# A change to a kernel

A Trainium2 kernel in raw Bass for eight cores. Each change is traced through the code before it is run; then its result is given, and at the end why.

## The inputs

From the reference program:

~~~python
kernel_name = 'mk_flamingo_gated_d2_seqx_r4_a01b9a'
~~~

The reference program's inputs, by name, type and shape, before any split over the cores:

~~~text
x: float32 [4, 512, 256]
ctx_1024: float32 [4, 512, 256]
mask_BxS2_bf1: bool [4, 512]
mask_Bx1xSxS2_if1: int32 [4, 1, 512, 512]
g_xattn: float32 [2]
g_ffn: float32 [2]
L0_xattn_Wq: float32 [256, 256]
L0_xattn_bq: float32 [256]
L0_xattn_Wk: float32 [256, 256]
L0_xattn_bk: float32 [256]
L0_xattn_Wv: float32 [256, 256]
L0_xattn_bv: float32 [256]
L0_xattn_Wp: float32 [256, 256]
L0_xattn_bp: float32 [256]
L0_ffn_w1: float32 [1024, 256]
L0_ffn_b1: float32 [1024]
L0_ffn_w2: float32 [256, 1024]
L0_ffn_b2: float32 [256]
L1_xattn_W_q: float32 [256, 256]
L1_xattn_b_q: float32 [256]
L1_xattn_W_k: float32 [256, 256]
L1_xattn_b_k: float32 [256]
L1_xattn_W_v: float32 [256, 256]
L1_xattn_b_v: float32 [256]
L1_xattn_W_o: float32 [256, 256]
L1_xattn_b_o: float32 [256]
L1_ffn_w_router: float32 [8, 256]
L1_ffn_w1_stack: float32 [8, 256, 256]
L1_ffn_w2_stack: float32 [8, 256, 256]
L1_ffn_ws1: float32 [512, 256]
L1_ffn_ws2: float32 [256, 512]
~~~

## The kernel

This version passes the check below. Parts that the changes do not touch are left out, as marked.

~~~python
from contextlib import ExitStack
import numpy as np
import concourse.bass as bass
import concourse.mybir as mybir
F32 = mybir.dt.float32
F32R = mybir.dt.float32r
BF16 = mybir.dt.bfloat16
I32 = mybir.dt.int32
U32 = mybir.dt.uint32
U8 = mybir.dt.uint8
ALU = mybir.AluOpType
ACT = mybir.ActivationFunctionType
AX = mybir.AxisListType
P = 128
CORES = 8
B, S, D = 4, 512, 256
SPLIT = CORES // B
Q = S // SPLIT
QT, KT, CT = Q // P, S // P, D // P
HEADS, HD = 16, 16
STACK = 4 * HD
GROUPS = HEADS // 2
BATCHES, IN_BATCH = 4, 4
SUM_ROWS = 3 * HD
VW = HD + 1
HID = 1024
HT = HID // P
EXPERTS, EF, SF = 8, 256, 512
SHARED = SF // EF
UNITS = SHARED + EXPERTS
UT = EF // P
EPS = 1e-5
BIG = float(2 ** 100)
LOWEST = -3e38
SCALE = HD ** -0.5
PROB_SLOTS = 4
WARM_START = 9
KHI, KLO, QHI, QLO = range(4)
EARLY_UNITS = 4
STAGES = 2
POOL_PAIR = 1
ON_DVE = (("KS", 0, 0, 0), ("KS", 1, 0, 0), ("QS", 0, 0, 1), ("QS", 1, 0, 1))
C_BQ0, C_BK0, C_BQ1, C_BK1 = 0, 2, 4, 6
C_B1, C_ONES, C_G, C_IOTA, C_EXP, C_BV = 8, 16, 17, 21, 29, 31
COLS = 35
R_BO, R_B2 = (0, 1), 2
ORDER = (
# ... lines 48 to 55 left out
    "MAX.0.3.2.0 PV.0.1.3 MAX.0.3.2.1 MAX.0.3.3.0 BV.0 UP.0 SC.0.2.0 MAX.0.3.3.1 SC.0.2.1 M.0.3 SC.0.2.2 ML.0.3 SC.0.2.3 E.0.1 "
    "PV.0.2.0 PV.0.2.1 LD.units1 PV.0.2.2 PV.0.2.3 LW.v SC.0.3.0 UP.1 LW.o OF.0.0 SC.0.3.1 SC.0.3.2 PV.0.3.0 E.0.2 SC.0.3.3 "
    "op.0.1 PV.0.3.1 UP.2 PV.0.3.2 "
    "PV.0.3.3 kp.1.0.0 LD.units2 E.0.3 kp.1.0.1 KH.1.0 OF.0.1 op.0.0 OP.0.0 OP.0.1 N.1 A1 T.1 KS.1.0.0 U0.0 LD.units3 U0.1 "
    "KS.1.0.1 A2 TB "
    "D0.0 kp.1.1.0 D0.1 UP.3 V.1.0 KP.1.1 N.2 v.1.0.0 UP.4 QP.1.0 v.1.0.1 kp.1.1.1 UP.5 T.2 KH.1.1 qp.1.0 qp.1.1 QH.1.0 "
    "QS.1.0.0 QS.1.0.1 QH.1.1 KS.1.1.0 "
    "MAX.1.0.0.0 UP.6 MAX.1.0.0.1 QS.1.1.0 QS.1.1.1 MAX.1.0.1.0 MAX.1.0.1.1 MAX.1.0.2.0 MAX.1.0.2.1 QP.1.1 MAX.1.0.3.0 MAX.1.0.3.1 "
    "KS.1.1.1 MAX.1.1.0.0 M.1.0 v.1.1.0 ML.1.0 v.1.1.1 MAX.1.1.0.1 BV.1 MAX.1.1.1.0 MAX.1.1.1.1 V.1.1 "
    "SC.1.0.0 MAX.1.1.2.0 SC.1.0.1 UP.7 MAX.1.1.2.1 MAX.1.1.3.0 SC.1.0.2 MAX.1.1.3.1 PV.1.0.0 PV.1.0.1 MAX.1.2.0.0 "
    "MAX.1.2.0.1 M.1.1 UP.8 ML.1.1 LD.units4 SC.1.0.3 MAX.1.2.1.0 MAX.1.2.1.1 PV.1.0.2 MAX.1.2.2.0 PV.1.0.3 MAX.1.2.2.1 MAX.1.2.3.0 "
    "SC.1.1.0 UP.9 MAX.1.2.3.1 MAX.1.3.0.0 SC.1.1.1 MAX.1.3.0.1 PV.1.1.0 M.1.2 MAX.1.3.1.0 ML.1.2 PV.1.1.1 MAX.1.3.1.1 MAX.1.3.2.0 "
    "E.1.0 SC.1.1.2 MAX.1.3.2.1 MAX.1.3.3.0 SC.1.1.3 MAX.1.3.3.1 PV.1.1.2 SC.1.2.0 PV.1.1.3 M.1.3 SC.1.2.1 ML.1.3 SC.1.2.2 PV.1.2.0 "
    "SC.1.2.3 PV.1.2.1 E.1.1 SC.1.3.0 PV.1.2.2 SC.1.3.1 PV.1.2.3 SC.1.3.2 OF.1.0 PV.1.3.0 SC.1.3.3 PV.1.3.1 PV.1.3.2 E.1.2 "
    "PV.1.3.3 E.1.3 op.1.0 OF.1.1 op.1.1 OP.1.0 OP.1.1 N.3 T.3 "
    "U1.0 U1.1 U1.2 RT D1.0 U1.3 D1.1 GATE U1.4 D1.2 U1.5 D1.3 U1.6 D1.4 U1.7 D1.5 U1.8 D1.6 U1.9 D1.7 D1.8 D1.9 "
)
def plan_all():
    return [tuple(int(v) if v.isdigit() else v for v in step.split(".")) for step in ORDER.split()]
def regions_of(plan):
    count, uses, turn = {}, {}, {"pair": 0, "single": 0}
    def use(key, region):
        uses[key] = (region, count.get(region, 0))
        count[region] = uses[key][1] + 1
    for e in plan:
        kind = e[0]
        if kind in ("KS", "SC", "U0", "U1") or kind == "kp" and e[3] == 0:
            use(("KP", *e[1:3]) if kind == "kp" else e, "AB"[turn["pair"] % 2])
            turn["pair"] += 1
        elif kind in ("M", "E", "OF", "A1", "A2", "RT", "T", "BV"):
            use(e, "H")
        elif kind == "qp" and e[2] == 1:
            use(("QP", *e[1:3]), "H")
        elif kind in ("MAX", "QS", "op", "D0", "qp") or kind == "D1" and e[1] < UNITS - 1 or kind == "v" and e[3] == 0:
            use((kind.upper(), *e[1:3]) if kind in ("qp", "op", "v") else e, "CD"[turn["single"] % 2])
            turn["single"] += 1
        elif kind == "PV" and e[3] == 0:
            use(("O", e[1], e[2]), "G")
    return uses
def bass_flamingo(nc, d, out):
    ctx = ExitStack()
    with ctx:
        def sb(name, shape, dt=F32, stack=ctx):
            return stack.enter_context(nc.sbuf_tensor(name, shape, dt))
        def sem(name):
            return ctx.enter_context(nc.semaphore(name))
        with ExitStack() as early:
# ... lines 103 to 107 left out
            rope_q = sb("rope_q", [P, 2, 2, Q], F32, early)
            mask8 = sb("mask8", [P, S + KT + QT], U8, early)
            m_key = sb("m_key", [P, S], BF16, early)
            a2_bc = sb("a2_bc", [P, D], F32, early)
# ... lines 112 to 114 left out
        with ExitStack() as early:
            sb("under_signs", [P, 2, CT, HID], F32, early)
            rope_k = sb("rope_k", [P, 2, 2, S], F32, early)
        we_late = sb("units_late", [P, UNITS - EARLY_UNITS, 2, 2, UT * D], F32R)
        we_early = sb("units_early", [P, EARLY_UNITS, 2, 2, UT * D], F32R)
        with ExitStack() as under:
            probs = sb("probs", [P, PROB_SLOTS, 2, 2, Q], F32, under)
        with ExitStack() as under:
            hid0_hi = sb("hid0_hi", [P, HT, Q], F32R, under)
            hid0_lo = sb("hid0_lo", [P, HT, Q], F32R, under)
        hid1 = sb("hid1", [P, 2, 2, UT, Q], F32R)
        raw1 = sb("raw1", [P, 2, UT, Q])
        sq1 = sb("sq1", [P, 2, UT, Q])
        stage = [sb(f"stage{j}", [P, 2048]) for j in range(STAGES)]
        k_op = sb("k_op", [P, GROUPS, S], F32R)
        q_op = sb("q_op", [P, GROUPS, Q], F32R)
        values = sb("values", [P, KT, HEADS, VW])
        w_att = sb("w_att", [P, 4, CT, D])
        ctx_t = sb("ctx_t", [P, CT, S])
        sel = sb("sel", [P, 4, IN_BATCH, P], F32R)
        consts = sb("consts", [P, 2 * P + COLS])
        ident, swap, cols = consts[:, 0:P], consts[:, P:2 * P], consts[:, 2 * P:]
        ident_b = sb("ident_b", [P, P], BF16)
        ones = sb("ones", [P, P])
        rows = sb("rows", [P, 3, D])
        key_bias = sb("key_bias", [P, KT])
        m_add_q = sb("m_add_q", [P, QT, S], BF16)
        m_add_k = sb("m_add_k", [P, KT, Q], BF16)
        x = sb("x_tok", [P, QT, D])
        xn = sb("xn", [P, QT, D])
# ... lines 145 to 171 left out
        hot = sb("hot", [P, 2, EXPERTS])
        gate = sb("gate", [P, QT, UNITS])
        def unit(e):
            return we_early[:, e] if e < EARLY_UNITS else we_late[:, e - EARLY_UNITS]
        ps = ctx.enter_context(nc.psum_tensor("ps", [P, 8, S], F32))
        VIEW = {"A": ps[:, 0:2, :], "B": ps[:, 2:4, :], "C": ps[:, 4, :], "D": ps[:, 5, :],
                "G": ps[:, 6, 0:Q], "H": ps[:, 7, :]}
        region_full = {r: sem(f"region_full_{r}") for r in VIEW}
        region_free = {r: sem(f"region_free_{r}") for r in VIEW}
        plan = plan_all()
        uses = regions_of(plan)
        def wait_full(eng, key):
            eng.wait_ge(region_full[uses[key][0]], uses[key][1] + 1)
        def wait_free(eng, key):
            eng.wait_ge(region_free[uses[key][0]], uses[key][1] + 1)
        def filled(ins, key):
            ins.then_inc(region_full[uses[key][0]], 1)
        def drained(ins, key):
            ins.then_inc(region_free[uses[key][0]], 1)
        def view(key):
            return VIEW[uses[key][0]]
        def unit_rows(e, t):
            return VIEW["HG"[t]][:, 0:D] if e == UNITS - 1 else view(("D1", e))[:, t * D:(t + 1) * D]
        x_in, ctx_in, mask_in = sem("x_in"), sem("ctx_in"), sem("mask_in")
        cols_in, rows_in, rt_in = sem("cols_in"), sem("rows_in"), sem("rt_in")
        tabk_in, tabq_in = sem("tabk_in"), sem("tabq_in")
        w_in = {w: sem(f"w{w}_in") for w in "kqvo"}
        W = {w: j for j, w in enumerate("kqvo")}
        stage_in = [sem(f"stage_in{j}") for j in range(STAGES)]
        stage_free = [sem(f"stage_free{j}") for j in range(STAGES)]
        mrow_in = [sem(f"mrow_in{j}") for j in range(2)]
        out_done = sem("out_done")
        warm_ok, sel_zero, g_zero = sem("warm_ok"), sem("sel_zero"), sem("g_zero")
        sel_ok, v_ones, ident_b_ok = sem("sel_ok"), sem("v_ones"), sem("ident_b_ok")
        tanh_ok, gates_ok, key_ok = sem("tanh_ok"), sem("gates_ok"), sem("key_ok")
        stats_ok = sem("stats_ok")
# ... lines 208 to 211 left out
        qp_ok, qsin_ok = sem("qp_ok"), sem("qsin_ok")
        mhi_ok = sem("mhi_ok")
        pv_done = sem("pv_done")
        signs_ok, sizes_ok, masks_ok = sem("signs_ok"), sem("sizes_ok"), sem("masks_ok")
        thi_ok, tlo_ok = sem("thi_ok"), sem("tlo_ok")
        gelu_ok, h0_hi_ok, h0_ok, h0_pool_ok = (sem(n) for n in ("gelu_ok", "h0_hi_ok", "h0_ok", "h0_pool_ok"))
        u0_half, table_ok = sem("u0_half"), sem("table_ok")
        kcos_ok, qcos_ok = sem("kcos_ok"), sem("qcos_ok")
        unit_ok, unit_hi_ok = sem("unit_ok"), sem("unit_hi_ok")
        last_ok, h1_last_ok = sem("last_ok"), sem("h1_last_ok")
        sq_ok, h1_hi_ok, h1_ok = sem("sq_ok"), sem("h1_hi_ok"), sem("h1_ok")
        diff_ok, exp_ok, gate_done = sem("diff_ok"), sem("exp_ok"), sem("gate_done")
        dve_chain, pool_chain = sem("dve_chain"), sem("pool_chain")
        LOADS = ["w1T", "w2T", "masks"] + [f"units{j}" for j in range(UNITS // 2)]
        def staged(name):
            n = LOADS.index(name)
            return stage[n % STAGES], stage_in[n % STAGES], n
        def stage_count(n):
            return sum(32 if LOADS[m] == "masks" else 16 for m in range(n % STAGES, n + 1, STAGES))
        def wait_staged(eng, name):
            _, s, n = staged(name)
            eng.wait_ge(s, stage_count(n))
        block = ctx.enter_context(nc.Block())
        @block.sync
        def _(sp):
            def load(dst, src, s):
                sp.dma_start(dst, src).then_inc(s, 16)
            def weight(l, w):
                load(w_att[:, W[w]], d[f"l{l}_w{w}"].rearrange("(k p) n -> p k n", p=P), w_in[w])
# ... lines 241 to 269 left out
            for e in plan:
# ... lines 271 to 280 left out
                elif e[0] == "LW":
                    w = e[1]
                    wait_full(sp, {"k": ("KP", 0, 1), "q": ("QP", 0, 1), "v": ("V", 0, 1), "o": ("OP", 0, 1)}[w])
                    weight(1, w)
                elif e[0] == "LD":
# ... lines 286 to 291 left out
        def _(pe):
            def before(key):
                region, n = uses[key]
                if n:
                    pe.wait_ge(region_free[region], n)
                return VIEW[region]
            def keys(l, ft, c):
                key = ("KP", l, ft)
                if c == 0:
                    before(key)
                    pe.wait_ge(ctx_in, 16)
                    pe.wait_ge(w_in["k"], 16 * (l + 1))
                mm = pe.matmul(view(key)[:, 0, :], w_att[:, W["k"], c, ft * P:(ft + 1) * P], ctx_t[:, c, :], start=(c == 0), stop=(c == CT - 1))
                if c == CT - 1:
                    if l:
                        filled(mm, key)
                    else:
                        mm.then_inc(kp_ok, 1)
            def queries(l, ft):
                key = ("QP", l, ft)
                wait_free(pe, ("T", 2 * l))
                before(key)
                pe.wait_ge(w_in["q"], 16 * (l + 1))
                for c in range(CT):
                    mm = pe.matmul(view(key)[:, 0:Q], w_att[:, W["q"], c, ft * P:(ft + 1) * P], xnT[:, c, :], start=(c == 0), stop=(c == CT - 1))
                if l:
                    filled(mm, key)
                else:
                    mm.then_inc(qp_ok, 1)
            def swapped_keys(l, ft):
                pe.wait_ge(cols_in, 16)
                pe.wait_ge(ksin_ok, ft + 1)
                filled(pe.matmul(view(("KP", l, ft))[:, 1, :], swap, rope_k[:, ft, 1, :], start=True, stop=True), ("KP", l, ft))
            def swapped_queries(l, ft):
                pe.wait_ge(cols_in, 16)
                pe.wait_ge(qcos_ok, ft + 1)
                pe.wait_ge(qsin_ok, ft + 1)
                filled(pe.matmul(view(("QP", l, ft))[:, Q:2 * Q], swap, rope_q[:, ft, 1, :], start=True, stop=True), ("QP", l, ft))
            def stack_keys(l, ft, half):
                key = ("KS", l, ft, half)
                o = before(key)
                pe.wait_ge(klo_ok, 2 * l + ft + 1)
                for j in range(2):
                    i = 2 * half + j
                    pe.matmul(o[:, j, :], sel[:, KHI, i, :], k_hi[:, :], start=True, stop=False)
                    mm = pe.matmul(o[:, j, :], sel[:, KLO, i, :], k_lo[:, :], start=False, stop=True)
                filled(mm, key)
            def stack_queries(l, ft, half):
                key = ("QS", l, ft, half)
                o = before(key).rearrange("p (h n) -> p h n", h=2)
                pe.wait_ge(qlo_ok, 2 * l + ft + 1)
                for j in range(2):
                    i = 2 * half + j
                    pe.matmul(o[:, j, :], sel[:, QHI, i, :], q_hi[:, :], start=True, stop=False)
                    mm = pe.matmul(o[:, j, :], sel[:, QLO, i, :], q_lo[:, :], start=False, stop=True)
                filled(mm, key)
            def value_rows(l, half, j):
                key = ("V", l, half)
                if j == 0:
                    before(key)
                    pe.wait_ge(w_in["v"], 16 * (l + 1))
                    pe.wait_ge(ctx_in, 16)
                t = KT // 2 * half + j
                for c in range(CT):
                    mm = pe.matmul(view(key)[:, j * D:(j + 1) * D], ctx_t[:, c, t * P:(t + 1) * P], w_att[:, W["v"], c, :], start=(c == 0), stop=(c == CT - 1))
                if j == KT // 2 - 1:
                    filled(mm, key)
            def head(b, i):
                g, a = divmod(i, 2)
                return slice(STACK * a, STACK * (a + 1)), a, 2 * b + g
            def max_scores(l, b, i, t):
                key = ("MAX", l, b, i, t)
                half, _, g = head(b, i)
                o = before(key)
                if i == 0 and t == 0:
                    wait_free(pe, ("KS", l, b // 2, b % 2))
                    wait_free(pe, ("QS", l, b // 2, b % 2))
                filled(pe.matmul(o, q_op[half, g, t * P:(t + 1) * P], k_op[half, g, :], start=True, stop=True), key)
            def max_rows(l, b):
                o = before(("M", l, b))
                for i in range(IN_BATCH):
                    for t in range(QT):
                        wait_free(pe, ("MAX", l, b, i, t))
                n = IN_BATCH * QT
                filled(pe.transpose(o[0:n, 0:P], max_q[:, l, n * b:n * (b + 1)], ident[:, :]), ("M", l, b))
            def scores(l, b, kt):
                key = ("SC", l, b, kt)
                o = before(key)
                n = BATCHES * l + b
                if l:
                    if b == 0 and kt == 0:
                        pe.wait_ge(masks_ok, 1)
                    for bank in range(2):
                        pe.matmul(o[:, bank, :].rearrange("p (h n) -> p h n", h=2), ident_b[:, :],
                                  m_add_k[:, kt, :].unsqueeze(1).to_broadcast([P, 2, Q]), start=True, stop=False)
                if kt == 0:
                    pe.wait_ge(mrow_in[n % 2], 32 * (n // 2 + 1))
                for i in range(IN_BATCH):
                    half, a, g = head(b, i)
                    mm = pe.matmul(o[:, a, (i // 2) * Q:(i // 2 + 1) * Q], k_op[half, g, kt * P:(kt + 1) * P],
                                   q_op[half, g, :], start=(l == 0), stop=(l == 0 or i >= 2))
                filled(mm, key)
            def weighted_values(l, b, kt):
                s = BATCHES * KT * l + KT * b + kt
                key = ("O", l, b)
                if kt == 0:
                    before(key)
                    pe.wait_ge(v_ones, 1)
                if b == 0 and kt in (0, KT // 2):
                    wait_free(pe, ("V", l, 2 * kt // KT))
                o = view(key)
                wait_free(pe, ("SC", l, b, kt))
                for i in range(IN_BATCH):
                    mm = pe.matmul(o[32 * i:32 * i + VW, :], values[:, kt, IN_BATCH * b + i, :], probs[:, s % PROB_SLOTS, i % 2, i // 2, :],
                                   start=(kt == 0), stop=(kt == KT - 1))
                mm.then_inc(pv_done, 1)
            def transposed(key, src):
                o = before(key)
                for j, a in enumerate(src):
                    mm = pe.transpose(o[:, j * P:(j + 1) * P], a, ident[:, :])
                filled(mm, key)
            def out_rows(l, t, c):
                key = ("OP", l, t)
                if c == 0:
                    before(key)
                    pe.wait_ge(pre_ok, 2 * l + 1)
                    pe.matmul(view(key)[:, 0:D], ident, x[:, t, :], start=True, stop=False)
                wait_free(pe, ("OF", l, c))
                pe.wait_ge(w_in["o"], 16 * (l + 1))
                mm = pe.matmul(view(key)[:, 0:D], o_feat[:, c, t * P:(t + 1) * P], w_att[:, W["o"], c, :], start=False, stop=(c == CT - 1))
                if c == CT - 1:
                    filled(mm, key)
            def up0(j):
                o = before(("U0", j)).rearrange("p b (h n) -> p (b h) n", h=2)
# ... lines 426 to 454 left out
            HI_LO = ((0, 0), (0, 1), (1, 0))
            def up1(e):
# ... lines 457 to 460 left out
                for j, (a, b) in enumerate(((0, 0), (1, 0), (0, 1))):
                    for f in range(UT):
                        for c in range(CT):
                            if e == 0 and f == 0 and c == 0 and b:
                                pe.wait_ge(tlo_ok, 1)
                            mm = pe.matmul(o[:, 0, f * Q:(f + 1) * Q], unit(e)[:, a, 0, c * EF + f * P:c * EF + (f + 1) * P],
                                           (xT_hi, xT_lo)[b][:, c, :], start=(f == 0 and c == 0 and j == 0), stop=(f == UT - 1 and c == CT - 1 and j == 2))
                filled(mm, ("U1", e))
            def down1(e):
                before(("D1", e))
                pe.wait_ge(h1_ok, e + 1)
                for t in range(QT):
                    for f in range(UT):
                        for j, (a, b) in enumerate(HI_LO):
                            mm = pe.matmul(unit_rows(e, t), hid1[:, b, e % 2, f, t * P:(t + 1) * P],
                                           unit(e)[:, a, 1, f * D:(f + 1) * D], start=(f == 0 and j == 0), stop=(f == UT - 1 and j == 2))
                filled(mm, ("D1", e))
            def last_down1():
                e = UNITS - 1
                wait_free(pe, ("RT",))
                pe.wait_ge(h1_hi_ok, UNITS)
                for b in range(2):
                    if b:
                        pe.wait_ge(h1_last_ok, 1)
                    for t in range(QT):
                        for a in range(2 - b):
                            for f in range(UT):
                                mm = pe.matmul(unit_rows(e, t), hid1[:, b, e % 2, f, t * P:(t + 1) * P],
                                               unit(e)[:, a, 1, f * D:(f + 1) * D], start=(b == a == f == 0), stop=(b == 1 and f == UT - 1))
                        if b:
                            mm.then_inc(last_ok, 1)
            def route():
                o = before(("RT",))
                wait_free(pe, ("T", 3))
                pe.wait_ge(rt_in, 16)
                for t in range(QT):
                    for c in range(CT):
                        mm = pe.matmul(o[:, t * EXPERTS:(t + 1) * EXPERTS], xnT[:, c, t * P:(t + 1) * P], w_rt[:, c, :],
                                       start=(c == 0), stop=(c == CT - 1))
                filled(mm, ("RT",))
            def warm(n):
                for _ in range(n):
                    pe.matmul(ps[:, 6, :], junk[:, 0, 0:P], junk[:, 0, :], start=True, stop=True)
            pe.wait_ge(warm_ok, 1)
            pe.wait_ge(g_zero, 1)
            warm(WARM_START)
            for e in plan:
                kind, a = e[0], e[1:]
                if kind == "WM":
                    warm(2)
                elif kind == "kp":
                    keys(*a)
                elif kind == "qp":
                    queries(*a)
                elif kind == "KR":
                    swapped_keys(*a)
                elif kind == "QR":
                    swapped_queries(*a)
                elif kind == "KS":
                    if e == ("KS", 0, 0, 0):
                        pe.wait_ge(sel_ok, 1)
                    stack_keys(*a)
                elif kind == "QS":
                    stack_queries(*a)
                elif kind == "v":
# ... lines 526 to 584 left out
        def _(act):
            act.wait_ge(cols_in, 16)
            act.activation(tanhg[:, :], cols[:, C_G:C_G + 4], ACT.Tanh).then_inc(tanh_ok, 1)
            for e in plan:
# ... lines 589 to 593 left out
                elif kind == "KH":
                    l, ft = a
                    n = 2 * l + ft
                    if l == 0:
                        wait_free(act, ("KP", l, ft))
                    else:
                        wait_full(act, ("KP", l, ft))
                    if n:
                        wait_full(act, ("KS", (n - 1) // 2, (n - 1) % 2, 1))
                    if l == 0:
                        act.copy(k_hi[:, :], rope_k[:, ft, 0, :]).then_inc(khi_ok, 1)
                    else:
                        act.activation(k_hi[:, :], view(("KP", l, ft))[:, 0, :], ACT.Identity, bias=cols[:, C_BK1 + ft:C_BK1 + ft + 1]).then_inc(khi_ok, 1)
                elif kind == "QH":
                    l, ft = a
                    n = 2 * l + ft
                    if l == 0:
                        wait_free(act, ("QP", l, ft))
                    else:
                        wait_full(act, ("QP", l, ft))
                    if n:
                        wait_full(act, ("QS", (n - 1) // 2, (n - 1) % 2, 1))
                    if l == 0:
                        act.copy(q_hi[:, :], rope_q[:, ft, 0, :]).then_inc(qhi_ok, 1)
                    else:
                        act.activation(q_hi[:, :], view(("QP", l, ft))[:, 0:Q], ACT.Identity, bias=cols[:, C_BQ1 + ft:C_BQ1 + ft + 1]).then_inc(qhi_ok, 1)
                elif kind == "KS":
                    l, ft, half = a
                    if e in ON_DVE:
                        continue
                    wait_full(act, e)
                    g = IN_BATCH * ft + 2 * half
                    drained(act.activation(k_op[:, g:g + 2, :], view(e), ACT.Identity, bias=cols[:, C_ONES:C_ONES + 1]), e)
                elif kind == "QS":
                    l, ft, half = a
                    if e in ON_DVE:
                        continue
                    wait_full(act, e)
                    g = IN_BATCH * ft + 2 * half
                    drained(act.copy(q_op[:, g:g + 2, :], view(e).rearrange("p (h n) -> p h n", h=2)), e)
                elif kind == "V":
                    l, half = a
                    wait_full(act, e)
                    if l:
                        act.wait_ge(pv_done, BATCHES * KT)
                    t = slice(KT // 2 * half, KT // 2 * (half + 1))
                    drained(act.copy(values[:, t, :, 0:HD], view(e).rearrange("p (t h c) -> p t h c", t=KT // 2, h=HEADS)), e)
                elif kind == "T":
                    n = a[0]
                    wait_full(act, e)
                    o = view(e).rearrange("p (c n) -> p c n", c=CT)
                    if n % 2 == 0:
                        drained(act.copy(xnT[:, :, :], o), e)
                    else:
                        act.copy(xT_hi[:, :, :], o).then_inc(thi_ok, 1)
                elif kind == "M":
                    l, b = a
                    n = BATCHES * l + b
                    wait_full(act, e)
                    if n >= 2:
                        act.wait_ge(mrow_in[n % 2], 32 * (n // 2))
                    act.activation(m_rows[:, n % 2, 0, :], view(e)[0:IN_BATCH * QT, 0:P], ACT.Identity, scale=-1.0).then_inc(mhi_ok, 1)
                elif kind == "SC":
                    l, b, kt = a
                    s = BATCHES * KT * l + KT * b + kt
                    wait_full(act, e)
                    if s >= PROB_SLOTS:
                        act.wait_ge(pv_done, s - PROB_SLOTS + 1)
                    if l == 0 and s == 0:
                        act.wait_ge(key_ok, 1)
                    if l and b == 0 and kt == 0:
                        wait_full(act, ("D0", 1))
                    o = probs[:, s % PROB_SLOTS, :, :, :].rearrange("p b h n -> p b (h n)")
                    bias = {"bias": key_bias[:, kt:kt + 1]} if l == 0 else {}
                    drained(act.activation(o, view(e), ACT.Exp, scale=SCALE, **bias), e)
                elif kind == "PV" and a[2] == KT - 1:
                    l, b = a[0], a[1]
                    key = ("O", l, b)
                    n = BATCHES * l + b
                    act.wait_ge(pv_done, KT * (n + 1))
                    if n >= 2:
                        wait_full(act, ("E", (n - 2) // BATCHES, (n - 2) % BATCHES))
                    drained(act.copy(o_heads[:, b % 2, :], view(key)), key)
                elif kind == "OF":
                    l, ft = a
                    wait_full(act, e)
                    if l and ft == 0:
                        wait_full(act, ("OP", 0, 1))
                    drained(act.copy(o_feat[:, ft, :], view(e)[:, 0:Q]), e)
                elif kind == "OP":
                    l, t = a
                    wait_full(act, e)
                    act.wait_ge(stats_ok, QT * (2 * l + 1) + t + 1)
                    act.copy(x[:, t, :], view(e)[:, 0:D]).then_inc(x_back, 1)
                elif kind == "BV":
                    l = a[0]
                    act.wait_ge(v_ones, 1)
                    if l:
                        wait_full(act, ("BV", 0))
                    for c in range(CT):
                        ins = act.activation(bv_wide[:, c, :], ones[:, :], ACT.Identity, scale=cols[:, C_BV + 2 * l + c:C_BV + 2 * l + c + 1])
# ... lines 695 to 701 left out
                elif kind == "U0":
# ... lines 703 to 705 left out
                    if j == 0:
                        wait_free(act, ("A1",))
                    for i in range(4):
                        ht = 4 * j + i
# ... lines 710 to 720 left out
                elif kind == "U1":
# ... lines 722 to 725 left out
                    elif n == 0:
                        act.wait_ge(pv_done, 2 * BATCHES * KT)
                    drained(act.activation(raw1[:, n % 2, :, :], view(e)[:, 0, :].rearrange("p (f n) -> p f n", f=UT), ACT.Relu), e)
                    act.wait_ge(sq_ok, n + 1)
                    if n >= 2:
                        wait_full(act, ("D1", n - 2))
                    act.copy(hid1[:, 0, n % 2, :, :], sq1[:, n % 2, :, :]).then_inc(h1_hi_ok, 1)
        @block.vector
        def _(dve):
            links = [0]
            def link(ins):
                links[0] += 1
                ins.then_inc(dve_chain, 1)
                dve.wait_ge(dve_chain, links[0])
            def tile_stats(t, rows):
                dve.bn_stats(stats[:, t, :], rows).then_inc(stats_ok, 1)
            def norm(n):
# ... lines 743 to 751 left out
                if n % 2:
                    dve.wait_ge(x_back, QT * (n // 2 + 1))
                    for t in range(QT):
                        dve.sem_inc(region_free[uses[("OP", n // 2, t)][0]], 1)
                dve.tensor_scalar(xn[:, 1, :], x[:, 1, :], mv[:, 1, 0:1], None, ALU.subtract).then_inc(xc_ok, 1)
                dve.wait_ge(rstd_ok, n + 1)
                dve.tensor_scalar(xn[:, 0, :], x[:, 0, :], mv[:, 0, 0:1], rstd[:, 0:1], ALU.subtract, ALU.mult).then_inc(xn_ok[0], 1)
            dve.memset(VIEW["G"], 0.0).then_inc(g_zero, 1)
            dve.memset(ones[:, :], 1.0)
            dve.memset(values[:, :, :, HD:VW], 1.0).then_inc(v_ones, 1)
            def selections():
                dve.wait_ge(cols_in, 16)
                dve.wait_ge(sel_zero, 1)
                s = sel[:, :, :, :].rearrange("p s i (a k d) -> p s i a k d", a=2, k=4)
                src = ident[:, :].rearrange("p (i a d) -> p i a d", a=2, i=IN_BATCH)
                for which, blocks in ((KHI, (0, 1)), (KLO, (2,)), (QHI, (0, 2)), (QLO, (1,))):
                    for k in blocks:
                        ins = dve.tensor_copy(s[:, which, :, :, k, :], src)
                ins.then_inc(sel_ok, 1)
                dve.tensor_copy(ident_b[:, :], ident[:, :]).then_inc(ident_b_ok, 1)
            maxima = []
            for e in plan:
# ... lines 774 to 792 left out
                elif kind == "KH":
                    l, ft = a
                    if l == 0 and ft == 0:
                        dve.wait_ge(khi_ok, 1)
                        wait_free(dve, ("KP", 0, 0))
                        dve.tensor_tensor(k_lo[:, :], rope_k[:, ft, 0, :], k_hi[:, :].bitcast(F32), ALU.subtract).then_inc(klo_ok, 1)
                    if l:
# ... lines 800 to 812 left out
                elif kind == "QR":
# ... lines 814 to 816 left out
                    dve.wait_ge(qcos_ok, ft + 1)
                    drained(dve.tensor_tensor(rope_q[:, ft, 0, :], rope_q[:, ft, 0, :], view(key)[:, Q:2 * Q], ALU.add), key)
                elif kind == "QH":
                    l, ft = a
                    dve.wait_ge(qhi_ok, 2 * l + ft + 1)
                    if l == 0:
                        wait_free(dve, ("QP", 0, ft))
                        dve.tensor_tensor(q_lo[:, :], rope_q[:, ft, 0, :], q_hi[:, :].bitcast(F32), ALU.subtract).then_inc(qlo_ok, 1)
                    else:
                        key = ("QP", l, ft)
                        drained(dve.scalar_tensor_tensor(q_lo[:, :], view(key)[:, 0:Q], cols[:, C_BQ1 + ft:C_BQ1 + ft + 1], q_hi[:, :].bitcast(F32), ALU.add, ALU.subtract), key)
                        wait_free(dve, key)
                        dve.sem_inc(qlo_ok, 1)
                elif kind == "KS" and e in ON_DVE:
                    l, ft, half = a
                    wait_full(dve, e)
                    g = IN_BATCH * ft + 2 * half
                    drained(dve.tensor_scalar(k_op[:, g:g + 2, :], view(e), cols[:, C_ONES:C_ONES + 1], None, ALU.add), e)
                elif kind == "QS" and e in ON_DVE:
                    l, ft, half = a
                    wait_full(dve, e)
                    g = IN_BATCH * ft + 2 * half
                    drained(dve.tensor_copy(q_op[:, g:g + 2, :], view(e).rearrange("p (h n) -> p h n", h=2)), e)
                elif kind == "MAX":
                    l, b, i, t = a
                    wait_full(dve, e)
                    mask = m_add_q[:, t, :] if l else m_key[:, :]
                    if b == 0 and i == 0 and t == 0:
                        dve.wait_ge(masks_ok if l else key_ok, 1)
                    col = IN_BATCH * QT * b + IN_BATCH * (i % 2) + QT * (i // 2) + t
                    if len(maxima) >= 2:
                        wait_free(dve, maxima[-2])
                    drained(dve.tensor_tensor_reduce(junk[:, len(maxima) % 2, :], view(e), mask, 1.0, LOWEST, ALU.add, ALU.max, max_q[:, l, col:col + 1]), e)
                    maxima.append(e)
                elif kind == "ML":
# ... lines 852 to 908 left out
                elif kind == "D0":
                    t = a[0]
                    wait_full(dve, e)
                    if t == 0:
                        wait_free(dve, ("A2",))
                    drained(dve.tensor_tensor(upd[:, :], view(e)[:, 0:D], a2_bc[:, :], ALU.mult), e)
                    wait_free(dve, e)
# ... lines 916 to 931 left out
                elif kind == "GATE":
# ... lines 933 to 937 left out
                    for t in range(QT):
                        dve.tensor_scalar(hot[:, 0, :], cols[:, C_IOTA:C_IOTA + EXPERTS], top_f[:, t, 0:1], g_w[:, t, 2:3], ALU.is_equal, ALU.mult)
                        link(dve.tensor_scalar(hot[:, 1, :], cols[:, C_IOTA:C_IOTA + EXPERTS], top_f[:, t, 1:2], g_w[:, t, 3:4], ALU.is_equal, ALU.mult))
                        link(dve.tensor_tensor(gate[:, t, SHARED:UNITS], hot[:, 0, :], hot[:, 1, :], ALU.add))
                elif kind == "U1":
                    n = a[0]
                    wait_free(dve, e)
                    if n >= 2:
                        dve.wait_ge(h1_ok, n - 1)
                    if n == UNITS - 1:
                        dve.wait_ge(sq_ok, n)
                    dve.tensor_tensor(sq1[:, n % 2, :, :], raw1[:, n % 2, :, :], raw1[:, n % 2, :, :], ALU.mult).then_inc(sq_ok, 1)
                elif kind == "D1":
                    n = a[0]
                    if n < UNITS - 1:
                        wait_full(dve, e)
                    for t in range(QT):
                        if n == UNITS - 1:
                            dve.wait_ge(last_ok, t + 1)
                        ins = dve.scalar_tensor_tensor(x[:, t, :], unit_rows(n, t), gate[:, t, n:n + 1], x[:, t, :], ALU.mult, ALU.add)
                        if n == UNITS - 1:
                            ins.then_inc(x_ok, 1)
                    if n < UNITS - 1:
                        drained(ins, e)
                        wait_free(dve, e)
                    if n == UNITS - 3:
                        dve.wait_ge(h1_hi_ok, UNITS)
                        u = UNITS - 1
                        dve.tensor_tensor(hid1[:, 1, u % 2, :, :], sq1[:, u % 2, :, :], hid1[:, 0, u % 2, :, :].bitcast(F32), ALU.subtract).then_inc(h1_last_ok, 1)
        @block.gpsimd
        def _(pool):
            links = [0]
            def link(ins):
                links[0] += 1
                ins.then_inc(pool_chain, 1)
                pool.wait_ge(pool_chain, links[0])
# ... lines 974 to 977 left out
            def gates():
                pool.wait_ge(mask_in, 16)
                pool.wait_ge(tanh_ok, 1)
                pool.tensor_scalar(tok_gate[:, :], mask8[:, S + KT:], tanhg[:, 0:1], 1.0, ALU.mult, ALU.mult)
                for t in range(QT):
                    ins = pool.tensor_scalar(gate[:, t, 0:SHARED], mask8[:, 0:SHARED], 0.0, tanhg[:, 3:4], ALU.mult, ALU.add)
                ins.then_inc(gates_ok, 1)
                pool.tensor_scalar(key_bias[:, :], mask8[:, S:S + KT], -1.0, BIG, ALU.add, ALU.mult)
                link(pool.tensor_scalar(m_key[:, :], mask8[:, 0:S], -1.0, BIG, ALU.add, ALU.mult))
                pool.sem_inc(key_ok, 1)
            def unit_parts(e):
                j = e // 2
                if e == EARLY_UNITS:
                    wait_full(pool, ("D0", 1))
                    pool.wait_ge(h0_ok, HT // 2 - 1)
                    pool.wait_ge(klo_ok, 2)
# ... lines 994 to 1002 left out
            def add_bias(n):
                pool.wait_ge(rows_in, 16)
                pool.wait_ge(gates_ok, 1)
                row = (R_BO[0], R_B2, R_BO[1])[n]
                for t in range(QT):
                    g = (tok_gate[:, t:t + 1], tanhg[:, 2:3], tanhg[:, 1:2])[n]
                    ins = pool.tensor_scalar(pre[:, t, :], rows[:, row, :], g, 1.0, ALU.mult, ALU.mult)
                link(ins)
                for t in range(QT):
                    pool.wait_ge(xn_ok[t], n + 1)
                pool.tensor_tensor(x[:, :, :], x[:, :, :], pre[:, :, :], ALU.add).then_inc(pre_ok, 1)
                pool.wait_ge(pre_ok, n + 1)
            for e in plan:
                kind, a = e[0], e[1:]
                if kind == "N":
                    n = a[0]
                    pool.wait_ge(var_ok, n + 1)
                    pool.wait_ge(cols_in, 16)
                    pool.tensor_tensor(rstd[:, :], var_e[:, :], half, ALU.pow).then_inc(rstd_ok, 1)
                    if n == 0:
                        gates()
# ... lines 1024 to 1028 left out
                elif e == ("KH", 0, 1):
                    wait_free(pool, ("KP", 0, 1))
                    pool.wait_ge(khi_ok, 2)
                    pool.tensor_tensor(k_lo[:, :], rope_k[:, 1, 0, :], k_hi[:, :].bitcast(F32), ALU.subtract).then_inc(klo_ok, 1)
# ... lines 1033 to 1064 left out
def rope_tables(first, n):
    inv = (1.0 / np.float32(10000.0) ** (np.arange(0, HD, 2, dtype=np.float32) / np.float32(HD))).astype(np.float32)
    angle = np.outer(np.arange(first, first + n, dtype=np.float32), inv).astype(np.float32)
    angle = np.concatenate([angle, angle], axis=1)
    sign = np.where(np.arange(HD) < HD // 2, 1.0, -1.0)
    sin = np.sin(angle) * sign
    return np.stack([np.tile(t.T, (P // HD, 1)) for t in (np.cos(angle), sin)], axis=1).astype(np.float32)
def expert_units(ws1, ws2, w1, w2):
    up = np.concatenate([ws1.reshape(SHARED, EF, D), w1]).transpose(0, 2, 1)
    down = np.concatenate([ws2.reshape(D, SHARED, EF).transpose(1, 2, 0), w2.transpose(0, 2, 1)])
    tiles = np.stack([up.reshape(UNITS, CT, P, EF), down.reshape(UNITS, UT, P, D)], axis=1)
    return tiles.transpose(0, 1, 3, 2, 4).reshape(UNITS, 2, P, UT * D)
def core_arrays(x, ctx_1024, mask_BxS2_bf1, mask_Bx1xSxS2_if1, g_xattn, g_ffn,
# ... lines 1078 to 1081 left out
    A = np.asarray
# ... lines 1083 to 1086 left out
    def columns(v):
        return v.reshape(-1, P).T
    def repeated(v):
        return np.broadcast_to(v, (P, v.shape[0]))
# ... lines 1091 to 1118 left out
def kernel(x, ctx_1024, mask_BxS2_bf1, mask_Bx1xSxS2_if1, g_xattn, g_ffn,
# ... lines 1120 to 1131 left out
    d = {name: nc.dram_tensor(f"in_{name}", a.shape, mybir.dt.from_np(a.dtype), kind="ExternalInput").ap()
         for name, a in maps[0].items()}
    out = nc.dram_tensor("out", [Q, D], F32, kind="ExternalOutput").ap()
# ... lines 1135 to 1138 left out
~~~

## The check

Each version is built for the chip and then run in the instruction-level simulator with its race detector on. The run must end, and the outputs must be finite and agree with the reference within bounds. A version can fail by a data race, a semaphore race, a deadlock, NaN or inf, wrong values, a read of memory that it has not written, or a refusal by the build. The simulator fills memory that was never written with NaN and refuses most reads of bytes that still belong to an earlier tile. The race detector takes semaphore waits and drains, with what follows from them, as order. Queue order serves between TensorE's matmuls and transposes, except in the row-tile case below; on another engine it does not order a compute instruction's write after an earlier compute instruction's read, whatever the distance. It also counts as data races, when nothing orders them, two engines on one PSUM bank and 32-partition quadrant, reads included; two matmuls from different row tiles of one tiling mode into one bank and quadrant; and two Pool instructions in which different Q7 cores both read or both write the same 16 partitions, the cores being counted from each operand's start partition. A wait on an engine's compute instruction covers its earlier compute instructions. Most reads of SBUF or PSUM bytes last written under another tensor's name are refused, padding included.

## Change 1, to the kernel above

~~~diff
--- before.py
+++ after.py
@@ -21,6 +21,7 @@
 STACK = 4 * HD
 GROUPS = HEADS // 2
 BATCHES, IN_BATCH = 4, 4
+KEY_GROUPS = GROUPS + IN_BATCH
 SUM_ROWS = 3 * HD
 VW = HD + 1
 HID = 1024
@@ -72,23 +73,44 @@
 )
 def plan_all():
     return [tuple(int(v) if v.isdigit() else v for v in step.split(".")) for step in ORDER.split()]
+def repeats_of(plan):
+    count, more = {}, 0
+    for e in plan:
+        if e[0] == "WM":
+            more += 1
+        elif e[0] == "MAX":
+            count[e], more = 1 + more, 0
+    return count
+def key_group(l, g):
+    return g if l == 0 else (GROUPS + g) % KEY_GROUPS
 def regions_of(plan):
-    count, uses, turn = {}, {}, {"pair": 0, "single": 0}
+    count, uses, pairs, place = {}, {}, 0, {e: n for n, e in enumerate(plan)}
+    until = dict.fromkeys("CDH", -1)
     def use(key, region):
         uses[key] = (region, count.get(region, 0))
         count[region] = uses[key][1] + 1
+    def emptied_by(key):
+        kind, *a = key
+        if kind == "OP":
+            return ("N", 2 * a[0] + 1)
+        if kind == "QP":
+            return ("QH" if a[0] else "QR", *a)
+        if kind == "M":
+            return ("ML", *a)
+        return key[:2] if kind == "D1" else key
     for e in plan:
         kind = e[0]
         if kind in ("KS", "SC", "U0", "U1") or kind == "kp" and e[3] == 0:
-            use(("KP", *e[1:3]) if kind == "kp" else e, "AB"[turn["pair"] % 2])
-            turn["pair"] += 1
-        elif kind in ("M", "E", "OF", "A1", "A2", "RT", "T", "BV"):
-            use(e, "H")
-        elif kind == "qp" and e[2] == 1:
-            use(("QP", *e[1:3]), "H")
-        elif kind in ("MAX", "QS", "op", "D0", "qp") or kind == "D1" and e[1] < UNITS - 1 or kind == "v" and e[3] == 0:
-            use((kind.upper(), *e[1:3]) if kind in ("qp", "op", "v") else e, "CD"[turn["single"] % 2])
-            turn["single"] += 1
+            use(("KP", *e[1:3]) if kind == "kp" else e, "AB"[pairs % 2])
+            pairs += 1
+        elif kind in ("MAX", "QS", "M", "E", "OF", "A1", "A2", "RT", "T", "BV", "op", "D0", "qp", "D1") or kind == "v" and e[3] == 0:
+            keys = [(kind.upper(), *e[1:3]) if kind in ("qp", "op", "v") else e]
+            if e == ("D1", UNITS - 1):
+                keys = [(*e, t) for t in range(QT)]
+            for key in keys:
+                region = min(until, key=until.get)
+                use(key, region)
+                until[region] = place[emptied_by(key)]
         elif kind == "PV" and e[3] == 0:
             use(("O", e[1], e[2]), "G")
     return uses
@@ -126,9 +148,9 @@
         raw1 = sb("raw1", [P, 2, UT, Q])
         sq1 = sb("sq1", [P, 2, UT, Q])
         stage = [sb(f"stage{j}", [P, 2048]) for j in range(STAGES)]
-        k_op = sb("k_op", [P, GROUPS, S], F32R)
+        k_op = sb("k_op", [P, KEY_GROUPS, S], F32R)
         q_op = sb("q_op", [P, GROUPS, Q], F32R)
-        values = sb("values", [P, KT, HEADS, VW])
+        values = sb("values", [P, 2, KT, HEADS, VW])
         w_att = sb("w_att", [P, 4, CT, D])
         ctx_t = sb("ctx_t", [P, CT, S])
         sel = sb("sel", [P, 4, IN_BATCH, P], F32R)
@@ -179,7 +201,7 @@
         region_full = {r: sem(f"region_full_{r}") for r in VIEW}
         region_free = {r: sem(f"region_free_{r}") for r in VIEW}
         plan = plan_all()
-        uses = regions_of(plan)
+        uses, repeats = regions_of(plan), repeats_of(plan)
         def wait_full(eng, key):
             eng.wait_ge(region_full[uses[key][0]], uses[key][1] + 1)
         def wait_free(eng, key):
@@ -191,7 +213,7 @@
         def view(key):
             return VIEW[uses[key][0]]
         def unit_rows(e, t):
-            return VIEW["HG"[t]][:, 0:D] if e == UNITS - 1 else view(("D1", e))[:, t * D:(t + 1) * D]
+            return view(("D1", e, t))[:, 0:D] if e == UNITS - 1 else view(("D1", e))[:, t * D:(t + 1) * D]
         x_in, ctx_in, mask_in = sem("x_in"), sem("ctx_in"), sem("mask_in")
         cols_in, rows_in, rt_in = sem("cols_in"), sem("rows_in"), sem("rt_in")
         tabk_in, tabq_in = sem("tabk_in"), sem("tabq_in")
@@ -218,7 +240,7 @@
         u0_half, table_ok = sem("u0_half"), sem("table_ok")
         kcos_ok, qcos_ok = sem("kcos_ok"), sem("qcos_ok")
         unit_ok, unit_hi_ok = sem("unit_ok"), sem("unit_hi_ok")
-        last_ok, h1_last_ok = sem("last_ok"), sem("h1_last_ok")
+        h1_last_ok = sem("h1_last_ok")
         sq_ok, h1_hi_ok, h1_ok = sem("sq_ok"), sem("h1_hi_ok"), sem("h1_ok")
         diff_ok, exp_ok, gate_done = sem("diff_ok"), sem("exp_ok"), sem("gate_done")
         dve_chain, pool_chain = sem("dve_chain"), sem("pool_chain")
@@ -366,7 +388,9 @@
                 if i == 0 and t == 0:
                     wait_free(pe, ("KS", l, b // 2, b % 2))
                     wait_free(pe, ("QS", l, b // 2, b % 2))
-                filled(pe.matmul(o, q_op[half, g, t * P:(t + 1) * P], k_op[half, g, :], start=True, stop=True), key)
+                for _ in range(repeats[key]):
+                    mm = pe.matmul(o, q_op[half, g, t * P:(t + 1) * P], k_op[half, key_group(l, g), :], start=True, stop=True)
+                filled(mm, key)
             def max_rows(l, b):
                 o = before(("M", l, b))
                 for i in range(IN_BATCH):
@@ -388,7 +412,7 @@
                     pe.wait_ge(mrow_in[n % 2], 32 * (n // 2 + 1))
                 for i in range(IN_BATCH):
                     half, a, g = head(b, i)
-                    mm = pe.matmul(o[:, a, (i // 2) * Q:(i // 2 + 1) * Q], k_op[half, g, kt * P:(kt + 1) * P],
+                    mm = pe.matmul(o[:, a, (i // 2) * Q:(i // 2 + 1) * Q], k_op[half, key_group(l, g), kt * P:(kt + 1) * P],
                                    q_op[half, g, :], start=(l == 0), stop=(l == 0 or i >= 2))
                 filled(mm, key)
             def weighted_values(l, b, kt):
@@ -402,7 +426,7 @@
                 o = view(key)
                 wait_free(pe, ("SC", l, b, kt))
                 for i in range(IN_BATCH):
-                    mm = pe.matmul(o[32 * i:32 * i + VW, :], values[:, kt, IN_BATCH * b + i, :], probs[:, s % PROB_SLOTS, i % 2, i // 2, :],
+                    mm = pe.matmul(o[32 * i:32 * i + VW, :], values[:, l, kt, IN_BATCH * b + i, :], probs[:, s % PROB_SLOTS, i % 2, i // 2, :],
                                    start=(kt == 0), stop=(kt == KT - 1))
                 mm.then_inc(pv_done, 1)
             def transposed(key, src):
@@ -477,7 +501,8 @@
                 filled(mm, ("D1", e))
             def last_down1():
                 e = UNITS - 1
-                wait_free(pe, ("RT",))
+                for t in range(QT):
+                    before(("D1", e, t))
                 pe.wait_ge(h1_hi_ok, UNITS)
                 for b in range(2):
                     if b:
@@ -488,7 +513,7 @@
                                 mm = pe.matmul(unit_rows(e, t), hid1[:, b, e % 2, f, t * P:(t + 1) * P],
                                                unit(e)[:, a, 1, f * D:(f + 1) * D], start=(b == a == f == 0), stop=(b == 1 and f == UT - 1))
                         if b:
-                            mm.then_inc(last_ok, 1)
+                            filled(mm, ("D1", e, t))
             def route():
                 o = before(("RT",))
                 wait_free(pe, ("T", 3))
@@ -506,9 +531,7 @@
             warm(WARM_START)
             for e in plan:
                 kind, a = e[0], e[1:]
-                if kind == "WM":
-                    warm(2)
-                elif kind == "kp":
+                if kind == "kp":
                     keys(*a)
                 elif kind == "qp":
                     queries(*a)
@@ -622,7 +645,9 @@
                     if e in ON_DVE:
                         continue
                     wait_full(act, e)
-                    g = IN_BATCH * ft + 2 * half
+                    if l and ft:
+                        wait_full(act, ("SC", 0, half, KT - 1))
+                    g = key_group(l, IN_BATCH * ft + 2 * half)
                     drained(act.activation(k_op[:, g:g + 2, :], view(e), ACT.Identity, bias=cols[:, C_ONES:C_ONES + 1]), e)
                 elif kind == "QS":
                     l, ft, half = a
@@ -634,10 +659,8 @@
                 elif kind == "V":
                     l, half = a
                     wait_full(act, e)
-                    if l:
-                        act.wait_ge(pv_done, BATCHES * KT)
                     t = slice(KT // 2 * half, KT // 2 * (half + 1))
-                    drained(act.copy(values[:, t, :, 0:HD], view(e).rearrange("p (t h c) -> p t h c", t=KT // 2, h=HEADS)), e)
+                    drained(act.copy(values[:, l, t, :, 0:HD], view(e).rearrange("p (t h c) -> p t h c", t=KT // 2, h=HEADS)), e)
                 elif kind == "T":
                     n = a[0]
                     wait_full(act, e)
@@ -758,7 +781,7 @@
                 dve.tensor_scalar(xn[:, 0, :], x[:, 0, :], mv[:, 0, 0:1], rstd[:, 0:1], ALU.subtract, ALU.mult).then_inc(xn_ok[0], 1)
             dve.memset(VIEW["G"], 0.0).then_inc(g_zero, 1)
             dve.memset(ones[:, :], 1.0)
-            dve.memset(values[:, :, :, HD:VW], 1.0).then_inc(v_ones, 1)
+            dve.memset(values[:, :, :, :, HD:VW], 1.0).then_inc(v_ones, 1)
             def selections():
                 dve.wait_ge(cols_in, 16)
                 dve.wait_ge(sel_zero, 1)
@@ -830,7 +853,9 @@
                 elif kind == "KS" and e in ON_DVE:
                     l, ft, half = a
                     wait_full(dve, e)
-                    g = IN_BATCH * ft + 2 * half
+                    if l and ft:
+                        wait_full(dve, ("SC", 0, half, KT - 1))
+                    g = key_group(l, IN_BATCH * ft + 2 * half)
                     drained(dve.tensor_scalar(k_op[:, g:g + 2, :], view(e), cols[:, C_ONES:C_ONES + 1], None, ALU.add), e)
                 elif kind == "QS" and e in ON_DVE:
                     l, ft, half = a
@@ -953,7 +978,7 @@
                         wait_full(dve, e)
                     for t in range(QT):
                         if n == UNITS - 1:
-                            dve.wait_ge(last_ok, t + 1)
+                            wait_full(dve, ("D1", n, t))
                         ins = dve.scalar_tensor_tensor(x[:, t, :], unit_rows(n, t), gate[:, t, n:n + 1], x[:, t, :], ALU.mult, ALU.add)
                         if n == UNITS - 1:
                             ins.then_inc(x_ok, 1)
~~~

### Trace

1. The diff in order.
 - KEY_GROUPS = 8 + 4 = 12.
 - `repeats_of` turns WM steps into extra MAX matmuls; `key_group` maps layer and group to a `k_op` slot.
 - `regions_of` gives banks C, D and H (4, 5, 7) to the use whose bank is emptied earliest in the plan; A/B and G keep their rules, except that D1.9 leaves G.
 - `k_op` becomes [P,12,512], `values` [P,2,4,16,17].
 - `unit_rows`, `last_down1` and the DVE's D1 use keys ("D1",9,t); `last_ok` goes.
 - MAX, SC and PV index the new buffers; KS on ACT and DVE gains a wait on ("SC",0,half,3); V loses its `pv_done` wait; the ones memset becomes five-dimensional.

2. Space. `k_op` grows by 4·2048 = 8192 B and `values` by 4352 B, 12,544 B per partition in all. Printed persistent tensors are large (units 80 KiB, `k_op` now 24 KiB), but lines 145 to 171 hold further allocations and some tensors are overlaid, so the total cannot be formed. The growth is a real residual risk against the roughly 208 KiB the Trainium skill's SBUF page gives.

3. `key_group`. Layer 0: g stays 0..7. Layer 1: g=0..3 gives 8..11; g=4..7 gives (12..15)%12 = 0..3. KS writes `k_op[:, g:g+2, :]` with bases 8, 10, 0, 2 for (ft,half) = (0,0), (0,1), (1,0), (1,1), and no slice wraps past 12. Readers use g = 2b or 2b+1 through the same function, and MAX waits for KS (b//2, b%2), whose base is 2b. Writer and reader agree.

4. Are layer 0 keys overwritten too early? Slots 2·half and 2·half+1 belong to layer 0 batch `half`. The new line waits for `("SC", 0, half, KT - 1)`, the last reader of that batch. In addition KS.1.1.x itself is filled by PE after every SC.0 step, and a full count from PE covers earlier PE reads. Slots 8..11 have no earlier reader.

5. `values`. Does removing `act.wait_ge(pv_done, BATCHES * KT)` expose layer 0 reads? PV reads `values[:, l, kt, ...]` and ACT writes `values[:, l, t, :, 0:HD]`; the halves are disjoint. The ones column is written for both halves by the memset, whose `v_ones` PE awaits at kt == 0. The memset pattern is [P,2,4,16,1], which is regular at step 17 elements; the trailing 1 is no real dimension, so it fits the four step/count pairs of the ISA layout. Did that wait also protect probs under hid0? U0.0 and U0.1 precede V.1.0 in ACT's order, so that protection lay elsewhere: U0 waits for A1, which PE issues after every PV.0.

6. WM. Each WM adds one matmul to the next MAX. Every repeat has start=True, the same operands and the same output, so the last leaves the intended product; only that one increments. All repeats use one row tile, so PE order suffices. G's partitions beyond the 17 rows are still written by `warm(WARM_START)` and the memset.

7. Region counts. Can an increment satisfy the wrong wait? Use n of a region is filled only after `region_free >= n`, and it is drained only after its full count. Each region is therefore serial, whichever engine drains. OP's two `sem_inc` calls look up `uses`, so they follow the new region. The three banks all have 512 columns, so T's `"p (c n)"` and QS's `"p (h n)"` keep their shapes.

8. Lookup in `place`. OP maps to N.1 and N.3, layer 1 QP to QH.1.x, M to ML.l.b, D1.9.t to D1.9; all these tokens are printed for the visible plan. Layer 0 QR steps lie in the omitted plan lines, but DVE handles kind QR.

9. Can PE block on a bank that a later PE step must fill? First trip visible: op.0.1 holds a bank until N.1; E.0.3 and OF.0.1 use the others, then op.0.0 takes one of these, leaving a third whose user is already behind. A1 takes that third bank, T.1 and A2 the two OP banks, D0.0 A1's, D0.1 T.1's. Each previous user is drained by a step ahead of the new one.

10. The odd case is V.1.0, whose plan place precedes v.1.0.0, giving a stale early `until`. Between v.1.0.0 and v.1.0.1 stand only UP.4 and QP.1.0, neither a region allocation, so nothing claims the half-filled bank. T.2 takes D0.0's bank, qp.1.0 D0.1's, qp.1.1 V.1.0's after ACT drains it; QS.1.0.0 takes T.2's and QS.1.0.1 QP.1.0's, which DVE drains at QH.1.0 with no need of QS.1.0.1. No cycle.

11. A middle trip: M.1.0 holds one bank until ML.1.0, v.1.1.0 another until V.1.1, MAX.1.1.0.1 the third. BV.1 picks M's bank, already scheduled as emptied; the next MAX picks the third. V's bank is not claimed before v.1.1.1 fills it.

12. End. op.1.0 and op.1.1 hold two banks, T.3 the third; RT takes an OP bank, D1.0 the other, D1.1 T.3's, D1.2 RT's. Even if RT is freed only at GATE, GATE precedes D1.2 and needs nothing from it. D1.6, D1.7, D1.8 then occupy all three, so D1.9.0 gets D1.6's and D1.9.1 D1.7's: two distinct banks, hence the separate start flags remain sound. DVE drains D1.7 before its wait on `h1_hi_ok`, then releases `h1_last_ok`; U1.9 precedes D1.7 in PE's order. PE proceeds.

13. `wait_full(dve, ("D1", n, t))` replaces `last_ok`: PE increments at the last b=1 matmul of t, so DVE reads bank t while PE writes only the other bank.

14. Did sharing H alone order some scratch buffer? PE reads remain covered by later full counts. DVE-to-DVE reuse between nearby E, A1, T and A2 steps formerly also passed through H's free count, and E.0.3 no longer waits for E.0.2. Their bodies, DVE lines 852 to 908 among them, are left out; whether they carry their own waits is not visible. MAX's `junk` has its explicit `maxima[-2]` wait, and `o_heads` its E wait.

15. Weighing. No printed line shows a fault. The riskiest new access is layer 1's KS write into slots 0..3, closed by `wait_full(..., ("SC", 0, half, KT - 1))` and PE order. Remaining doubt is the space total first, then an unseen scratch that H ordered. The forecast is a pass.

Verdict before the run: it passes the check (chance of passing: 75 in 100).

### Result

The version passed the check.

## Why change 1 passed

A near version deadlocked:

~~~text
DeadlockException: Deadlock detected!
simulate(): machine quiescent with 10 timeline(s) still parked — deadlock:
  Core 0: PE waits for ACT, ACT waits for PE.
  Core 0: PE is stuck at I-563 (EventSemaphore, just before kernel.py:431): region_free_H (Sem111) is 16 and must be >= 17. ACT I-1569 (TensorCopy, kernel.py:652) would add 1, but comes 20 instructions after I-1542, where ACT is stuck; 24 more instructions would add to it.
[cut]
~~~

From that version to this one:

~~~diff
--- before.py
+++ after.py
@@ -85,13 +85,23 @@
     return g if l == 0 else (GROUPS + g) % KEY_GROUPS
 def regions_of(plan):
-    count, uses, turn = {}, {}, {"pair": 0, "single": 0}
+    count, uses, pairs, place = {}, {}, 0, {e: n for n, e in enumerate(plan)}
+    until = dict.fromkeys("CDH", -1)
     def use(key, region):
         uses[key] = (region, count.get(region, 0))
         count[region] = uses[key][1] + 1
+    def emptied_by(key):
+        kind, *a = key
+        if kind == "OP":
+            return ("N", 2 * a[0] + 1)
+        if kind == "QP":
+            return ("QH" if a[0] else "QR", *a)
+        if kind == "M":
+            return ("ML", *a)
+        return key[:2] if kind == "D1" else key
     for e in plan:
         kind = e[0]
         if kind in ("KS", "SC", "U0", "U1") or kind == "kp" and e[3] == 0:
-            use(("KP", *e[1:3]) if kind == "kp" else e, "AB"[turn["pair"] % 2])
-            turn["pair"] += 1
+            use(("KP", *e[1:3]) if kind == "kp" else e, "AB"[pairs % 2])
+            pairs += 1
         elif kind in ("MAX", "QS", "M", "E", "OF", "A1", "A2", "RT", "T", "BV", "op", "D0", "qp", "D1") or kind == "v" and e[3] == 0:
             keys = [(kind.upper(), *e[1:3]) if kind in ("qp", "op", "v") else e]
@@ -99,6 +109,7 @@
                 keys = [(*e, t) for t in range(QT)]
             for key in keys:
-                use(key, "CDH"[turn["single"] % 3])
-                turn["single"] += 1
+                region = min(until, key=until.get)
+                use(key, region)
+                until[region] = place[emptied_by(key)]
         elif kind == "PV" and e[3] == 0:
             use(("O", e[1], e[2]), "G")
~~~

The likeliest break was PE asking for a bank whose holder is emptied only after a later PE step. `op.0.1` is such a holder: OP is freed by `dve.sem_inc(region_free[uses[("OP", n // 2, t)][0]], 1)` in `norm`, after `x_back` has counted both OP copies, and the plan puts `OP.0.0 OP.0.1 N.1` behind `op.0.0`.

The near version dealt single uses round-robin, `"CDH"[turn["single"] % 3]`. Layer 0 has 54 of them before A1 (32 MAX, 4 QS, 4 M, 4 E, 2 each of qp, v, OF and op, one T, one BV), the last four being `op.0.1`, E.0.3, OF.0.1, `op.0.0`. Counted from 0, `op.0.1` is 50 and `op.0.0` 53, both on H, as uses 16 and 17. That matches `region_free_H` at 16 needing 17. PE waits for its own unfinished bank; ACT is stuck, likely on OP's full count. The ACT copy named is likely V.1.0 (number 59 in the same count, also H), merely a later adder.

Here `return ("N", 2 * a[0] + 1)` marks that bank busy until N.1, and `region = min(until, key=until.get)` gives `op.0.0` another. The rule comes from the code: PE issues in order and `before` waits for the bank's previous user.

The trace in hindsight. Step 9 decided it: it gives `op.0.1` its bank "until N.1" and places `op.0.0` elsewhere, exactly the pair on which the near version stopped. Steps 10 to 12 repeat the walk for V.1.0, M.1.0 and the D1 tail, and the recount agrees.

The pass settles the space doubt of step 2 and shows no fault from the E, A1, T and A2 reuse of step 14. Step 14 rested on left-out DVE lines, step 2 on left-out allocations, and step 8 on omitted plan tokens for layer 0's QR. The simulator's pass does not establish the chip's timing.

To carry over. When uses with different lifetimes are dealt to shared PSUM banks, list for each the plan step that empties it and check that no PE step before that one takes the same bank; equal rotation does not ensure this.
